# A change to a kernel

A Trainium2 kernel in raw Bass. Each change is traced through the code before it is run; then its result is given, and at the end why.

## The inputs

The reference program's inputs, by name, type and shape:

~~~text
x: float32 [16, 256, 256]
ctx_768: float32 [16, 120, 192]
mask_BxS_bf1: bool [16, 256]
mask_BxS2_bf1: bool [16, 120]
L0_xattn_Wq: float32 [256, 512]
L0_xattn_Wk: float32 [192, 512]
L0_xattn_Wv: float32 [192, 512]
L0_xattn_Wo: float32 [512, 256]
L0_xattn_bo: float32 [256]
L0_ffn_weight: float32 [256, 256]
L0_ffn_bias: float32 [256]
L1_xattn_w_q: float32 [256, 256]
L1_xattn_b_q: float32 [256]
L1_xattn_w_k: float32 [192, 256]
L1_xattn_b_k: float32 [256]
L1_xattn_w_v: float32 [192, 256]
L1_xattn_b_v: float32 [256]
L1_xattn_w_o: float32 [256, 256]
L1_xattn_b_o: float32 [256]
L1_ffn_gate_w: float32 [16, 256]
L1_ffn_expert_w: float32 [16, 256, 256]
L1_ffn_expert_b: float32 [16, 256]
L2_xattn_Wq: float32 [256, 1024]
L2_xattn_Wk: float32 [192, 1024]
L2_xattn_Wv: float32 [192, 1024]
L2_xattn_Wout: float32 [1024, 256]
L2_xattn_bout: float32 [256]
L2_ffn_ternary_weight: int32 [256, 256]
L2_ffn_bias: float32 [256]
L2_ffn_act_scale: float32 []
L3_xattn_Wq: float32 [256, 128]
L3_xattn_Wk: float32 [192, 128]
L3_xattn_Wv: float32 [192, 256]
L3_xattn_W_film_in: float32 [256, 512]
L3_xattn_b_film_in: float32 [512]
L3_xattn_W_film_out: float32 [256, 512]
L3_xattn_b_film_out: float32 [512]
L3_xattn_g_norm_in: float32 [256]
L3_xattn_b_norm_in: float32 [256]
L3_xattn_g_norm_out: float32 [256]
L3_xattn_b_norm_out: float32 [256]
L3_xattn_g_ffn: float32 [256]
L3_xattn_b_ffn: float32 [256]
L3_xattn_W1: float32 [256, 1024]
L3_xattn_b1: float32 [1024]
L3_xattn_W2: float32 [1024, 256]
L3_xattn_b2: float32 [256]
L3_xattn_log_dt: float32 [256]
L3_xattn_A_re: float32 [256, 64]
L3_xattn_A_im: float32 [256, 64]
L3_xattn_C_re: float32 [256, 64]
L3_xattn_C_im: float32 [256, 64]
L3_xattn_D_skip: float32 [256]
L3_xattn_mod_gate: float32 []
L3_ffn_Wr: float32 [8, 256]
L3_ffn_Wqkv: float32 [8, 256, 384]
L3_ffn_Wo: float32 [8, 128, 256]
~~~

## The kernel

This version passes the check below. Parts that the changes do not touch are left out, as marked.

~~~python
from contextlib import ExitStack
import numpy as np
import concourse.bass as bass
# ... lines 4 to 9 stand in the diff
ALU = mybir.AluOpType
ACT = mybir.ActivationFunctionType
AX = mybir.AxisListType
P = 128
B, S, D = 16, 256, 256
NCTX, DC = 120, 192
LANES = S // P
TILES = B * LANES
DK = D // P
CP = DC // 2
LN_EPS = 1e-5
ROUND = 1.5 * 2.0 ** 23
class Counter:
    def __init__(self, sem):
        self.sem, self.base = sem, 0
    def count(self, n):
        return self.base + n + 1
class Chain:
    def __init__(self, eng, sem):
        self.eng, self.sem, self.n = eng, sem, 0
    def restart(self):
        if self.n:
            self.eng.sem_clear(self.sem)
        self.n = 0
    def restart_always(self):
        self.eng.sem_clear(self.sem)
        self.n = 0
    def link(self, instruction):
        self.n += 1
        instruction.then_inc(self.sem, 1)
        self.eng.wait_ge(self.sem, self.n)
# ... lines 41 to 48 left out
class Whole:
    def __init__(self, nc, io, ctx):
        self.nc, self.io = nc, io
        self.x_res = ctx.enter_context(nc.sbuf_tensor("x_res", [P, TILES + 1, D], F32))
        self.ident = ctx.enter_context(nc.sbuf_tensor("ident", [P, P], F32))
        self.ident16 = ctx.enter_context(nc.sbuf_tensor("ident16", [P, P], BF16))
        self.ones = ctx.enter_context(nc.sbuf_tensor("ones", [P, P], F32))
# ... lines 56 to 58 left out
        self.mean_var = ctx.enter_context(nc.sbuf_tensor("mean_var", [P, LANES, 2], F32))
# ... lines 60 to 68 left out
    def lane(self, s):
        return self.psum[:, 4 * s:4 * s + 4, :]
    def advance(self, **events):
        for name, n in events.items():
            self.counters[name].base += n
LOOKED_BACK = ("x_updated", "kv_ready", "exped", "attn_ready", "gated_used", "prob_t_psum", "prob_t_ready",
               "prob_t_ready2", "film_out_ready", "xn_kept", "xn_t_psum", "gather_psum", "gather_kept", "rope_kept")
def load_x(nc, w):
    loaded = w.counter("inputs_loaded")
    for name in LOOKED_BACK:
        w.counter(name).base = 1
    with nc.Block() as block:
        @block.sync
        def _(sp):
# ... lines 83 to 85 left out
            step = TILES // 4
            for c in range(4):
                sp.dma_start(w.x_res[:, c * step:(c + 1) * step, :],
                             x_tiles[:, c * step:(c + 1) * step, :]).then_inc(loaded.sem, 16)
            sp.dma_start(w.ident[:, :], w.io["ident"]).then_inc(loaded.sem, 16)
            sp.wait_ge(loaded.sem, 16 * 5)
        @block.vector
        def _(dve):
            dve.memset(w.ones[:, :], 1.0)
            dve.memset(w.x_res[:, TILES, :], 0.0)
# ... lines 96 to 98 left out
            dve.tensor_copy(w.ident16[:, :], w.ident[:, :])
    loaded.base += 16 * 5
def store_x(nc, w, out):
    stored = w.counter("output_stored")
    with nc.Block() as block:
        @block.sync
        def _(sp):
            out_tiles = out.rearrange("b (l p) d -> p (b l) d", p=P)
            step = TILES // 4
            for c in range(4):
                sp.dma_start(out_tiles[:, c * step:(c + 1) * step, :],
                             w.x_res[:, c * step:(c + 1) * step, :]).then_inc(stored.sem, 16)
            sp.wait_ge(stored.sem, 16 * 4)
def layernorm_stats(dve, w, chain, u, s):
    chain.link(dve.bn_stats(w.stats[:, s, :], w.x_res[:, u, :]))
    dve.bn_aggr(w.mean_var[:, s, :], w.stats[:, s, :]).then_inc(w.counter("stats_ready").sem, 1)
def layernorm_rstd(pool, w, chain, u, s):
    pool.wait_ge(w.counter("stats_ready").sem, w.counter("stats_ready").count(u))
    chain.link(pool.tensor_tensor(w.rstd[:, s:s + 1], w.mean_var[:, s, 1:2], w.eps[:, 0:1], ALU.add))
    pool.tensor_tensor(w.rstd[:, s:s + 1], w.rstd[:, s:s + 1], w.neg_half[:, 0:1],
                       ALU.pow).then_inc(w.counter("rstd_ready").sem, 1)
def layernorm_apply(dve, w, xn, u, s):
    dve.wait_ge(w.counter("rstd_ready").sem, w.counter("rstd_ready").count(u))
    return dve.tensor_scalar(xn, w.x_res[:, u, :], w.mean_var[:, s, 0:1], w.rstd[:, s:s + 1],
                             ALU.subtract, ALU.mult)
def transpose_tile(pe, w, xn, bank, ident):
    for k in range(DK):
        last = pe.transpose(bank[:, k * P:(k + 1) * P], xn[:, k * P:(k + 1) * P], ident)
    return last
def attention_stage(tag, heads, dim, q_w, k_w, v_w, o_w, o_b, q_b=None, k_b=None, v_b=None):
# ... lines 129 to 132 left out
    scale = float(dim) ** -0.5
    def stage(nc, w, ctx):
        io = w.io
        def sb(name, shape, dt=F32):
            return ctx.enter_context(nc.sbuf_tensor(f"{tag}_{name}", shape, dt))
# ... lines 138 to 149 left out
        xn = sb("xn", [P, LANES, D])
        xn_t = sb("xn_t", [P, LANES, DK, P])
        q_t = sb("q_t", [P, LANES, parts, P])
        top = sb("top", [P, LANES, per, parts])
        total = sb("total", [P, LANES, per, parts])
# ... lines 155 to 160 left out
        loaded = w.counter("weights_loaded")
# ... lines 162 to 187 left out
        all_loaded = loaded.base + 16 * len(loads)
        sig = w.counter
        ctx_copied, kv_ready, kv_copied = sig("ctx_copied"), sig("kv_ready"), sig("kv_copied")
        xn_ready, xn_t_psum, xn_t_ready = sig("xn_ready"), sig("xn_t_psum"), sig("xn_t_ready")
        q_psum, q_ready = sig("q_psum"), sig("q_ready")
        scores_psum, shifted, exped = sig("scores_psum"), sig("shifted"), sig("exped")
        inverse_ready, normalised = sig("inverse_ready"), sig("normalised")
# ... lines 195 to 199 left out
        with nc.allow_non_contiguous_dma(reason="padded weights"), nc.Block() as block:
# ... lines 201 to 208 left out
            def _(pool):
# ... lines 210 to 217 left out
                with pool.Fori(0, B) as i:
# ... lines 219 to 223 left out
                    for s in range(LANES):
                        u = i * LANES + s
                        pool.wait_ge(inverse_ready.sem, inverse_ready.count(u))
                        pool.tensor_tensor(
                            prob[:, s, :, :, :], prob[:, s, :, :, :],
                            total[:, s, :, :].unsqueeze(3).to_broadcast([P, per, parts, NCTX]),
                            ALU.mult).then_inc(normalised.sem, 1)
# ... lines 231 to 279 left out
            def _(act):
                act.wait_ge(loaded.sem, all_loaded)
                with act.Fori(0, B) as i:
# ... lines 283 to 294 left out
                    for s in range(LANES):
                        u = i * LANES + s
                        act.wait_ge(shifted.sem, shifted.count(u))
                        act.activation(prob[:, s, :, :, :], prob[:, s, :, :, :], ACT.Exp,
                                       scale=scale).then_inc(exped.sem, 1)
# ... lines 300 to 306 left out
            def _(pe):
                pe.wait_ge(loaded.sem, all_loaded)
                with pe.Fori(0, B) as i:
# ... lines 310 to 334 left out
                    pe.wait_ge(kv_copied.sem, kv_copied.base + 2 * i + 2)
                    for s in range(LANES):
# ... lines 337 to 342 left out
                        last.then_inc(scores_psum.sem, 1)
                    for s in range(LANES):
                        pe.wait_ge(normalised.sem, normalised.count(i * LANES + s))
# ... lines 346 to 366 left out
        loaded.base = all_loaded
        if padded:
            cleared.base += 1
        w.advance(ctx_copied=B, kv_ready=B, kv_copied=2 * B)
# ... lines 371 to 375 left out
def quantised_stage(tag, prepare):
    per_token = tag == "int8"
    def stage(nc, w, ctx):
        io = w.io
        def sb(name, shape, dt=F32):
            return ctx.enter_context(nc.sbuf_tensor(f"{tag}_{name}", shape, dt))
# ... lines 382 to 385 left out
        xn = sb("xn", [P, LANES, D])
# ... lines 387 to 392 left out
        sig = w.counter
        xn_ready, xn_t_psum, xn_t_ready = sig("xn_ready"), sig("xn_t_psum"), sig("xn_t_ready")
        out_psum, x_updated, x_biased = sig("out_psum"), sig("x_updated"), sig("x_biased")
        with nc.Block() as block:
# ... lines 397 to 409 left out
            def _(dve):
                chain = Chain(dve, w.chains["dve"])
                with dve.Fori(0, B) as i:
                    for s in range(LANES):
                        layernorm_stats(dve, w, chain, i * LANES + s, s)
                    for s in range(LANES):
# ... lines 416 to 431 left out
                        dve.tensor_scalar(x_q[:, s, :], xn[:, s, :], 127.0, None,
                                          ALU.min).then_inc(xn_ready.sem, 1)
# ... lines 434 to 449 left out
            def _(act):
                with act.Fori(0, B) as i:
                    for s in range(LANES):
                        u = i * LANES + s
                        act.wait_ge(xn_t_psum.sem, xn_t_psum.count(u))
                        act.activation(x_qt[:, s, :, :],
                                       w.lane(s)[:, 0, 0:P].bitcast(BF16).rearrange("p (k t) -> p k t", t=P),
                                       ACT.Copy).then_inc(xn_t_ready.sem, 1)
            @block.tensor
            def _(pe):
                with pe.Fori(0, B) as i:
                    for s in range(LANES):
                        pe.wait_ge(xn_ready.sem, xn_ready.count(i * LANES + s))
                        transpose_tile(pe, w, x_q[:, s, :], w.lane(s)[:, 0, 0:P].bitcast(BF16),
                                       w.ident16[:, :]).then_inc(xn_t_psum.sem, 1)
                    for s in range(LANES):
                        u = i * LANES + s
                        pe.wait_ge(xn_t_ready.sem, xn_t_ready.count(u))
                        for k in range(DK):
                            last = pe.matmul(w.lane(s)[:, 1, 0:D], x_qt[:, s, k, :], w_t[:, k, :],
                                             start=(k == 0), stop=(k == DK - 1))
                        last.then_inc(out_psum.sem, 1)
        w.advance(**{name: TILES for name in (
            "stats_ready", "rstd_ready", "xn_ready", "xn_t_psum", "xn_t_ready", "out_psum",
            "x_updated", "x_biased")})
    return stage
def prepare_int8(nc, w, sb, w_t, w_scale, bias):
    weight = sb("weight", [P, DK, D])
# ... lines 478 to 481 left out
    loaded, quantised, turned = w.counter("weights_loaded"), w.counter("w_quantised"), w.counter("w_turned")
    all_loaded = loaded.base + 32
    with nc.Block() as block:
        @block.sync
        def _(sp):
            sp.dma_start(weight[:, :, :], w.io["L0_ffn_weight"].rearrange("(m p) n -> p m n", p=P)
# ... lines 488 to 491 left out
        def _(dve):
            chain = Chain(dve, w.chains["dve"])
            dve.wait_ge(loaded.sem, all_loaded)
            chain.link(dve.tensor_reduce(amax[:, :], weight[:, :, :], AX.X, ALU.max,
                                         apply_absolute_value=True))
            chain.link(dve.tensor_scalar(amax[:, :], amax[:, :], 1e-8, 1.0 / 127.0, ALU.max, ALU.mult))
            chain.link(dve.reciprocal(inverse[:, :], amax[:, :]))
            for m in range(DK):
                chain.link(dve.tensor_scalar(weight[:, m, :], weight[:, m, :], inverse[:, m:m + 1], ROUND,
                                             ALU.mult, ALU.add))
                chain.link(dve.tensor_scalar(weight[:, m, :], weight[:, m, :], ROUND, -128.0,
                                             ALU.subtract, ALU.max))
                chain.link(dve.tensor_scalar(w_q[:, m, :], weight[:, m, :], 127.0, None, ALU.min))
                chain.link(dve.tensor_scalar(diag[:, m, :], w.ident[:, :], amax[:, m:m + 1], None, ALU.mult))
            dve.engine_nop().then_inc(quantised.sem, 1)
            dve.wait_ge(turned.sem, turned.count(0))
# ... lines 508 to 510 left out
            chain.restart()
        @block.tensor
        def _(pe):
# ... lines 514 to 519 left out
            for m in range(DK):
                last = pe.matmul(w.psum[:, 1, m * P:(m + 1) * P], w.ones[:, :], diag[:, m, :],
                                 start=True, stop=True)
            last.then_inc(turned.sem, 1)
    loaded.base = all_loaded
    w.advance(w_quantised=1, w_turned=1)
def prepare_ternary(nc, w, sb, w_t, w_scale, bias):
    weight = sb("weight", [P, DK, D], I32)
    loaded = w.counter("weights_loaded")
    all_loaded = loaded.base + 48
    with nc.Block() as block:
        @block.sync
        def _(sp):
            sp.dma_start(weight[:, :, :], w.io["ternary_t"].rearrange("(k p) n -> p k n", p=P)
                         ).then_inc(loaded.sem, 16)
            sp.dma_start(bias[:, :], w.io["L2_ffn_bias"].partition_broadcast(P)).then_inc(loaded.sem, 16)
            sp.dma_start(w_scale[:, 0:1], w.io["act_scale"].partition_broadcast(P)).then_inc(loaded.sem, 16)
            sp.wait_ge(loaded.sem, all_loaded)
        @block.vector
        def _(dve):
            chain = Chain(dve, w.chains["dve"])
            dve.wait_ge(loaded.sem, all_loaded)
            chain.link(dve.tensor_scalar(w_scale[:, 0:1], w_scale[:, 0:1], 1e-5, None, ALU.max))
            chain.link(dve.reciprocal(w_scale[:, 1:2], w_scale[:, 0:1]))
            chain.link(dve.tensor_scalar(w_t[:, :, :], weight[:, :, :], -1.0, None, ALU.add))
            chain.restart()
    loaded.base = all_loaded
EXPERTS = 16
PAIRS = EXPERTS // 2
def experts_stage(nc, w, ctx):
    io = w.io
    def sb(name, shape, dt=F32):
# ... lines 552 to 561 stand in the diff
    best = sb("best", [P, LANES, 8])
    best_at = sb("best_at", [P, LANES, 8], U32)
    at = sb("at", [P, LANES, 2])
    pick = sb("pick", [P, LANES, 2, EXPERTS])
# ... lines 566 to 699 stand in the diff
    scale = 1.5 * float(dim) ** -0.5
    chunk = 4 * NCTX
    chunks = B // 4
    TURN = 4
    NORM_AT, TURN_AT, QUERY_AT = 2, 3, 5
    io = w.io
    def sb(name, shape, dt=F32):
        return ctx.enter_context(nc.sbuf_tensor(f"global_{name}", shape, dt))
    KEYS = B * NCTX
    KT = KEYS // P
    k_t = sb("k_t", [P, heads, KEYS])
    v = sb("v", [P, KT, inner])
    sig = w.counter
    loaded, projected, copied = sig("weights_loaded"), sig("kv_ready"), sig("kv_copied")
    with ExitStack() as once, nc.Block() as block:
        wk = once.enter_context(nc.sbuf_tensor("global_wk", [CP, 2, inner], F32))
        wv = once.enter_context(nc.sbuf_tensor("global_wv", [CP, 2, inner], F32))
        ctx_t = once.enter_context(nc.sbuf_tensor("global_ctx_t", [CP, 2, KEYS], F32))
        all_loaded = loaded.base + 48
        groups = [("k", h, c) for h in range(heads) for c in range(chunks)]
        groups += [("v", t, c) for t in range(KT) for c in range(inner // 512)]
        @block.sync
        def _(sp):
            for dst, src in ((wk[:, :, :], io["L2_xattn_Wk"].rearrange("(k p) n -> p k n", p=CP)),
                             (ctx_t[:, :, :], io["ctx_t"].rearrange("(k p) b j -> p k (b j)", p=CP)),
                             (wv[:, :, :], io["L2_xattn_Wv"].rearrange("(k p) n -> p k n", p=CP))):
                sp.dma_start(dst, src).then_inc(loaded.sem, 16)
# ... lines 727 to 752 left out
        def _(act):
            for n in range(1, len(groups), 2):
                act.wait_ge(projected.sem, projected.count(n))
                act.activation(*place(n), ACT.Copy).then_inc(sig("kv_copied2").sem, 1)
    loaded.base = all_loaded
    w.advance(kv_ready=len(groups), kv_copied=(len(groups) + 1) // 2, kv_copied2=len(groups) // 2)
    wq = sb("wq", [P, DK, inner])
    wo = sb("wo", [P, heads, D])
    xn = sb("xn", [P, D])
    xn_t = sb("xn_t", [P, DK, P])
    q_t = sb("q_t", [P, heads, P])
    top = sb("top", [P, chunks])
# ... lines 765 to 770 left out
    all_loaded = loaded.base + 32
    turns = [list(range(t * TURN, min((t + 1) * TURN, KT))) for t in range(chunks)]
    xn_ready, xn_t_psum, xn_t_ready = sig("xn_ready"), sig("xn_t_psum"), sig("xn_t_ready")
    q_psum, q_ready = sig("q_psum"), sig("q_ready")
    scores_psum, bias_ready, exped = sig("scores_psum"), sig("shifted"), sig("exped")
# ... lines 776 to 778 left out
    with nc.Block() as block:
# ... lines 780 to 785 left out
        def _(pool):
            chain = Chain(pool, w.chains["pool"])
            with pool.Fori(0, TILES + 1) as u:
                chain.restart_always()
                layernorm_rstd(pool, w, chain, u, 0)
            chain.restart_always()
        @block.vector
        def _(dve):
            chain = Chain(dve, w.chains["dve"])
            dve.wait_ge(loaded.sem, all_loaded)
            def maximum(n, h):
                for c in range(chunks):
                    dve.wait_ge(scores_psum.sem, scores_psum.count(n * chunks + c))
                    ins = dve.tensor_reduce(top[:, c:c + 1], w.psum[:, c, 0:chunk], AX.X, ALU.max)
                chain.link(ins)
                chain.link(dve.tensor_reduce(bias[:, h % 2:h % 2 + 1], top[:, :], AX.X, ALU.max))
                dve.tensor_scalar(bias[:, h % 2:h % 2 + 1], bias[:, h % 2:h % 2 + 1], -scale, None,
                                  ALU.mult).then_inc(bias_ready.sem, 1)
# ... lines 804 to 809 left out
            def output(u, h):
# ... lines 811 to 816 left out
                dve.scalar_tensor_tensor(w.x_res[:, u, :], w.psum[:, 7, 0:D], inverse[:, h % 2:h % 2 + 1],
                                         w.x_res[:, u, :], ALU.mult, ALU.add).then_inc(x_updated.sem, 1)
# ... lines 819 to 822 left out
            def normalise(u):
                layernorm_stats(dve, w, chain, u, 0)
                layernorm_apply(dve, w, xn[:, :], u, 0).then_inc(xn_ready.sem, 1)
# ... lines 826 to 850 left out
        def _(act):
            act.wait_ge(loaded.sem, all_loaded)
            def exponential(n, h):
                act.wait_ge(bias_ready.sem, bias_ready.count(n))
                for c in range(chunks):
                    act.activation(prob[:, h % 2, c * chunk:(c + 1) * chunk], w.psum[:, c, 0:chunk], ACT.Exp,
                                   bias=bias[:, h % 2:h % 2 + 1], scale=scale,
                                   accum_out=part_sum[:, h % heads, c:c + 1]).then_inc(exped.sem, 1)
            def normalised(u):
                act.wait_ge(xn_t_psum.sem, xn_t_psum.count(u))
                act.activation(xn_t[:, :, :], w.psum[:, 4, 0:D].rearrange("p (k t) -> p k t", t=P),
                               ACT.Copy).then_inc(xn_t_ready.sem, 1)
            normalised(0)
            exponential(0, 0)
            with act.Fori(0, TILES) as u:
                for h in range(heads):
                    n = u * heads + h
                    act.wait_ge(prob_t_psum.sem, prob_t_psum.count(n * chunks + 1))
                    act.activation(prob_t[:, 1, :, :], w.psum[:, 5, :].rearrange("p (k t) -> p k t", t=P),
                                   ACT.Copy).then_inc(odd_ready.sem, 1)
# ... lines 871 to 874 left out
                    act.activation(attn_t[:, h % 2, :], w.psum[:, 6, 0:P], ACT.Copy).then_inc(attn_ready.sem, 1)
        @block.tensor
        def _(pe):
            pe.wait_ge(loaded.sem, all_loaded)
            def scores(n, h, first=False):
                for c in range(chunks):
                    if not first:
                        pe.wait_ge(exped.sem, exped.count((n - 1) * chunks + c))
                    pe.matmul(w.psum[:, c, 0:chunk], q_t[:, h, :], k_t[:, h, c * chunk:(c + 1) * chunk],
                              start=True, stop=True).then_inc(scores_psum.sem, 1)
            def turn(n, h, t):
                if t == 0:
                    pe.wait_ge(exped.sem, exped.count(n * chunks + chunks - 1))
# ... lines 888 to 909 left out
            def normalised(u):
                pe.wait_ge(xn_ready.sem, xn_ready.count(u))
                transpose_tile(pe, w, xn[:, :], w.psum[:, 4, :], w.ident[:, :]).then_inc(xn_t_psum.sem, 1)
            def queries(u, c):
                pe.wait_ge(xn_t_ready.sem, xn_t_ready.count(u))
# ... lines 915 to 954 left out
    loaded.base = all_loaded
    n_heads = TILES * heads
    w.advance(**{name: TILES + 1 for name in ("stats_ready", "rstd_ready", "xn_ready", "xn_t_psum", "xn_t_ready")})
    w.advance(q_psum=2 * TILES + 2, q_ready=2 * TILES + 2, shifted=n_heads + 1)
    w.advance(scores_psum=(n_heads + 1) * chunks, exped=(n_heads + 1) * chunks)
    w.advance(**{name: n_heads for name in ("attn_psum", "attn_ready", "out_psum", "x_updated")})
    w.advance(prob_t_psum=n_heads * chunks, prob_t_ready=n_heads * 2, prob_t_ready2=n_heads * 2)
# ... lines 962 to 974 left out
FREQ = 2 * S
GROUP = P // SEQ_A
TWO_PI = 6.283185
def spectral_kernel(nc, w, ctx):
    io = w.io
    def keep(name, shape):
        return ctx.enter_context(nc.sbuf_tensor(f"ssm_{name}", shape, F32))
    by_cos, by_sin, by_last = (keep(n, [P, DK, D]) for n in ("by_cos", "by_sin", "by_last"))
    sig = w.counter
    loaded, gathered = sig("weights_loaded"), sig("lags_gathered")
    made, turned, spectra = sig("states_made"), sig("states_tanh"), sig("spectra_psum")
    lag_psum, lag_copied = sig("lag_psum"), sig("lag_copied")
    dve_done, act_done = sig("ssm_dve"), sig("ssm_act")
    with ExitStack() as once, nc.Block() as block:
        def sb(name, shape):
            return once.enter_context(nc.sbuf_tensor(f"ssm_{name}", shape, F32))
# ... lines 991 to 1000 left out
        n_loads = 12
        all_loaded = loaded.base + 16 * n_loads
# ... lines 1003 to 1017 left out
        def _(act):
# ... lines 1019 to 1026 left out
            for n, t in enumerate((sin, cos, half)):
                ins = act.activation(t[:, :], angle[:, n, :], ACT.Sin, scale=TWO_PI)
# ... lines 1029 to 1123 left out
    loaded.base = all_loaded
    gathered.base += 16 * GROUP
    w.advance(ssm_dve=4, ssm_act=7, states_made=1, lag_psum=1, lag_copied=1, spectra_psum=1)
    return by_cos, by_sin, by_last
def selective_stage(nc, w, ctx):
# ... lines 1129 to 1131 left out
    scale = float(dim) ** -0.5
    io = w.io
    by_cos, by_sin, by_last = spectral_kernel(nc, w, ctx)
    def sb(name, shape, dt=F32):
        return ctx.enter_context(nc.sbuf_tensor(f"sel_{name}", shape, dt))
# ... lines 1137 to 1143 left out
    gate = sb("gate", [P, 1])
# ... lines 1145 to 1161 left out
    top = sb("top", [P, heads, LANES])
    best = sb("best", [P, heads, LANES, 8])
    total = sb("total", [P, heads, LANES])
# ... lines 1165 to 1181 left out
    sig = w.counter
    loaded = sig("weights_loaded")
# ... lines 1184 to 1200 left out
    all_loaded = loaded.base + 16 * len(loads)
# ... lines 1202 to 1239 left out
    with nc.allow_non_contiguous_dma(reason="biases by partition"), nc.Block() as block:
# ... lines 1241 to 1281 left out
        def _(dve):
# ... lines 1283 to 1290 left out
            def stats(half, i, which, x):
                st, mean_var, _ = norms[half]
                for s in range(LANES):
                    ins = dve.bn_stats(st[:, s, :], x(s))
                link(ins)
                for s in range(LANES):
                    ins = dve.bn_aggr(mean_var[:, s, :], st[:, s, :])
                ins.then_inc(norm_events(half, i, which)[0].sem, 1)
            def normalise(half, i, which, x, to):
# ... lines 1300 to 1302 left out
                for s in range(LANES):
                    ins = dve.tensor_scalar(to[:, s, :], x(s), mean_var[:, s, 0:1], r[:, s:s + 1],
                                            ALU.subtract, ALU.mult)
                return ins
            def a(step, i, par):
# ... lines 1308 to 1322 left out
                if step == 3:
                    before(dve, "scores_psum", i)
                    shape = [P, heads, LANES, NCTX]
                    for s in range(LANES):
                        ins = dve.tensor_tensor(score[:, :, s, :], w.psum[:, 0:heads, s * NCTX:(s + 1) * NCTX],
# ... lines 1328 to 1334 left out
                    for turn in range(top_k // 8):
                        src = score if turn == 0 else rest
                        for hd, s in lanes:
                            ins = dve.max(best[:, hd, s, :], src[:, hd, s, :])
                        link(ins)
                        for hd, s in lanes:
                            ins = dve.match_replace(rest[:, hd, s, :], best[:, hd, s, :], src[:, hd, s, :],
                                                    -1.0e30)
                        link(ins)
                    dve.engine_nop().then_inc(c_["shifted"].sem, 1)
                if step == 4:
# ... lines 1346 to 1353 left out
                    for s in range(LANES):
                        ins = dve.tensor_scalar(mean[:, s, :], score[:, 0, s, :], total[:, 0, s:s + 1], None,
                                                ALU.mult)
                    link(ins)
                    for hd in range(1, heads):
                        for s in range(LANES):
                            ins = dve.scalar_tensor_tensor(mean[:, s, :], score[:, hd, s, :],
# ... lines 1361 to 1408 left out
        def _(act):
            act.wait_ge(loaded.sem, all_loaded)
            def a(step, i, par):
# ... lines 1412 to 1415 left out
                if step == 4:
                    before(act, "shifted", i)
                    act.activation(score[:, :, :, :], score[:, :, :, :], ACT.Exp, scale=scale)
                    act.activation(rest[:, :, :, :], rest[:, :, :, :], ACT.Exp,
                                   scale=scale).then_inc(c_["exped"].sem, 1)
# ... lines 1421 to 1431 left out
            def b(step, i, par):
# ... lines 1433 to 1436 left out
                if step == 3:
                    for c in range(4):
                        act.wait_ge(sig("hid_psum").sem, sig("hid_psum").count(i * 4 + c))
                        for m in range(2):
                            j = 2 * c + m
                            ins = act.activation(hid[:, j, :, :], w.psum[:, 4 + c, m * D:(m + 1) * D]
# ... lines 1443 to 1447 left out
        def _(pe):
            pe.wait_ge(loaded.sem, all_loaded)
            def a(step, i, par):
                if step == 0:
# ... lines 1452 to 1460 left out
                    for k in range(DK):
                        for s in range(LANES):
                            at = (k * LANES + s) * P
# ... lines 1464 to 1472 left out
                if step == 2:
                    before(pe, "kv_copied", i)
                    before(pe, "q_ready", i)
                    for s in range(LANES):
                        for hd in range(heads):
                            part = slice(hd * dim, (hd + 1) * dim)
                            last = pe.matmul(w.psum[:, hd, s * NCTX:(s + 1) * NCTX], q_t[part, s, :],
                                             k_t[part, :], start=True, stop=True)
                    last.then_inc(c_["scores_psum"].sem, 1)
                if step == 4:
# ... lines 1483 to 1492 left out
                    for n in range(2):
                        for s in range(LANES):
                            bank = w.psum[:, 2 * n + s, :]
# ... lines 1496 to 1499 left out
            def b(step, i, par):
# ... lines 1501 to 1516 left out
                if step == 2:
                    before(pe, "h_affine", i)
                    for k in range(DK):
                        for s in range(LANES):
                            at = (k * LANES + s) * P
# ... lines 1522 to 1543 left out
    loaded.base = all_loaded
    w.advance(**{name: B for name in once})
    w.advance(film_out_ready=B, hid_psum=4 * B, hid_ready=4 * B, stats_a=2 * B, rstd_a=2 * B, stats_b=2 * B,
              rstd_b=2 * B)
def chosen_attention_stage(nc, w, ctx):
    experts, slots, hp, rotate = 8, 32, 128, 64
    scale = float(hp) ** -0.5
    HALF = experts // 2
    GROUPS = 2
    io = w.io
    N = B * slots
    def sb(name, shape, dt=F32):
        return ctx.enter_context(nc.sbuf_tensor(f"cho_{name}", shape, dt))
# ... lines 1557 to 1565 left out
    iota = sb("iota", [P, slots])
# ... lines 1567 to 1571 left out
    best = sb("best", [P, 8])
    xn = sb("xn", [P, LANES, D])
    xn_t = sb("xn_t", [P, LANES, DK, P])
# ... lines 1575 to 1578 left out
    sig = w.counter
    loaded = sig("weights_loaded")
# ... lines 1581 to 1587 left out
    all_loaded = loaded.base + 16 * len(loads)
    xn_ready, xn_t_psum, xn_t_ready = sig("xn_ready"), sig("xn_t_psum"), sig("xn_t_ready")
    gate_psum, exped = sig("scores_psum"), sig("exped")
    stepped, turned = sig("choice_step"), sig("choice_turned")
# ... lines 1592 to 1680 left out
    loaded.base = all_loaded
    w.advance(choice_step=3, choice_turned=3)
# ... lines 1683 to 1727 left out
    w.advance(xn_kept=B, hot_ready=TILES, gather_psum=B, gather_kept=2 * B, rope_kept=2 * B)
# ... lines 1729 to 1774 left out
    w.advance(qkv_psum=experts, half_swapped=2 * experts, qkv_kept=experts, v_kept=experts)
# ... lines 1776 to 1778 left out
    top = sb("top", [P, GROUPS])
    total = sb("total", [P, GROUPS])
# ... lines 1781 to 1785 left out
    staged, scores_psum, shifted = sig("staged"), sig("scores_psum"), sig("shifted")
# ... lines 1787 to 1791 left out
    inverse_ready = sig("inverse_ready")
# ... lines 1793 to 1895 left out
    w.advance(staged=B)
# ... lines 1897 to 1917 left out
    last = np.cos(np.pi * t)
    with_last = sin.copy()
    with_last[:, 0] = last
    weight = np.where(f == 0, 1.0, 2.0) / FREQ
# ... lines 1922 to 1946 left out
    def turned(name, *axes):
        return np.ascontiguousarray(np.transpose(array(name), axes or None))
# ... lines 1949 to 1961 left out
    for part in ("A_re", "A_im", "C_re", "C_im"):
# ... lines 1963 to 1971 left out
    arrays, io = {}, {}
    for name, a in lay_out(inputs).items():
        arrays[f"in_{name}"] = a
        io[name] = nc.dram_tensor(f"in_{name}", a.shape, mybir.dt.from_np(a.dtype), kind="ExternalInput").ap()
# ... lines 1976 to 1979 left out
~~~

## The check

Each version is built for the chip and then run in the instruction-level simulator with its race detector on. The run must end, and the outputs must be finite and agree with the reference within bounds. A version can fail by a data race, a semaphore race, a deadlock, NaN or inf, wrong values, a read of memory that it has not written, or a refusal by the build. The simulator fills memory that was never written with NaN and refuses most reads of bytes that still belong to an earlier tile. The race detector takes semaphore waits and drains, with what follows from them, as order. Queue order serves between TensorE's matmuls and transposes, except in the row-tile case below; on another engine it does not order a compute instruction's write after an earlier compute instruction's read, whatever the distance. It also counts as data races, when nothing orders them, two engines on one PSUM bank and 32-partition quadrant, reads included; two matmuls from different row tiles of one tiling mode into one bank and quadrant; and two Pool instructions in which different Q7 cores both read or both write the same 16 partitions, the cores being counted from each operand's start partition. A wait on an engine's compute instruction covers its earlier compute instructions. Most reads of SBUF or PSUM bytes last written under another tensor's name are refused, padding included.

## Change 1, to the kernel above

~~~diff
--- before.py
+++ after.py
@@ -4,6 +4,7 @@
 from concourse import mybir
 F32 = mybir.dt.float32
 BF16 = mybir.dt.bfloat16
+F32R = mybir.dt.float32r
 I32 = mybir.dt.int32
 U32 = mybir.dt.uint32
 U8 = mybir.dt.uint8
@@ -552,10 +553,18 @@
         return ctx.enter_context(nc.sbuf_tensor(f"moe_{name}", shape, dt))
     gate = sb("gate", [P, DK, EXPERTS])
     we = sb("we", [P, DK, EXPERTS, D])
-    be = sb("be", [1, EXPERTS, D])
+    we_high = sb("we_high", [P, DK, EXPERTS, D], F32R)
+    we_low = sb("we_low", [P, DK, EXPERTS, D], F32R)
+    be = sb("be", [2, EXPERTS, D])
+    be_high = sb("be_high", [2, EXPERTS, D], F32R)
+    be_parts = sb("be_parts", [2, EXPERTS, D], F32R)
+    ones_r = sb("ones_r", [2, P], F32R)
+    is_low = sb("is_low", [2, 1])
     iota = sb("iota", [P, EXPERTS])
     xn = sb("xn", [P, LANES, D])
     xn_t = sb("xn_t", [P, LANES, DK, P])
+    xn_high = sb("xn_high", [P, LANES, DK, P], F32R)
+    xn_low = sb("xn_low", [P, LANES, DK, P], F32R)
     top = sb("top", [P, LANES])
     e = sb("e", [P, LANES, EXPERTS])
     total = sb("total", [P, LANES])
@@ -566,134 +575,191 @@
     weight = sb("weight", [P, LANES, EXPERTS])
     RING = 3
     gated = sb("gated", [P, RING, 2, D])
+    CUTS = 4
+    EC = EXPERTS // CUTS
     sig = w.counter
     loaded = sig("weights_loaded")
-    n_loads = 5
-    all_loaded = loaded.base + 16 * n_loads
+    few_loaded = loaded.base + 16 * 4
+    cut_loaded, high_ready, low_ready = sig("cut_loaded"), sig("we_high_ready"), sig("we_low_ready")
+    bias_ready = sig("expert_bias_ready")
     xn_ready, xn_t_psum, xn_t_ready = sig("xn_ready"), sig("xn_t_psum"), sig("xn_t_ready")
+    parts_ready = sig("xn_parts_ready")
     gate_psum, shifted, exped = sig("scores_psum"), sig("shifted"), sig("exped")
     weights_ready = sig("inverse_ready")
     expert_psum, gated_ready, gated_used = sig("expert_psum"), sig("gated_ready"), sig("gated_used")
+    STATS_AT, NORM_AT, TURN_AT, GATE_AT, SHIFT_AT, EXP_AT, PICK_AT = 0, 1, 2, 4, 4, 5, 6
     with nc.Block() as block:
         @block.sync
         def _(sp):
             sp.dma_start(gate[:, :, :], io["gate_t"].rearrange("(k p) e -> p k e", p=P)).then_inc(loaded.sem, 16)
-            for k in range(DK):
-                sp.dma_start(we[:, k, :, :], io["expert_t"][k * P:(k + 1) * P, :, :]).then_inc(loaded.sem, 16)
-            sp.dma_start(be[:, :, :], io["L1_ffn_expert_b"].rearrange("(a e) n -> a e n", a=1)
-                         ).then_inc(loaded.sem, 16)
             sp.dma_start(iota[:, :], io["iota"][0:EXPERTS].partition_broadcast(P)).then_inc(loaded.sem, 16)
-            sp.wait_ge(loaded.sem, all_loaded)
+            for row in range(2):
+                sp.dma_start(be[row:row + 1, :, :], io["L1_ffn_expert_b"].rearrange("(a e) n -> a e n", a=1)
+                             ).then_inc(loaded.sem, 16)
+            for c in range(CUTS):
+                for k in range(DK):
+                    sp.dma_start(we[:, k, c * EC:(c + 1) * EC, :],
+                                 io["expert_t"][k * P:(k + 1) * P, c * EC:(c + 1) * EC, :]
+                                 ).then_inc(cut_loaded.sem, 16)
+            sp.wait_ge(cut_loaded.sem, cut_loaded.base + 16 * CUTS * DK)
         @block.gpsimd
         def _(pool):
             chain = Chain(pool, w.chains["pool"])
+            def prepare(u, s):
+                layernorm_rstd(pool, w, chain, u, s)
+                pool.wait_ge(xn_t_ready.sem, xn_t_ready.count(u))
+                chain.link(pool.tensor_copy(xn_high[:, s, :, :], xn_t[:, s, :, :]))
+                pool.tensor_tensor(xn_low[:, s, :, :], xn_t[:, s, :, :], xn_high[:, s, :, :].bitcast(F32),
+                                   ALU.subtract).then_inc(parts_ready.sem, 1)
+            prepare(0, 0)
             with pool.Fori(0, B) as i:
+                chain.restart_always()
                 for s in range(LANES):
-                    layernorm_rstd(pool, w, chain, i * LANES + s, s)
-                chain.restart()
+                    prepare(i * LANES + s + 1, 1 - s)
+            chain.restart_always()
         @block.vector
         def _(dve):
             chain = Chain(dve, w.chains["dve"])
-            dve.wait_ge(loaded.sem, all_loaded)
+            dve.wait_ge(loaded.sem, few_loaded)
+            def shift(u, s):
+                logits = w.lane(s)[:, 0, 0:EXPERTS]
+                dve.wait_ge(gate_psum.sem, gate_psum.count(u))
+                chain.link(dve.tensor_reduce(top[:, s:s + 1], logits, AX.X, ALU.max))
+                dve.tensor_scalar(e[:, s, :], logits, top[:, s:s + 1], None, ALU.subtract
+                                  ).then_inc(shifted.sem, 1)
+            def pick_two(u, s):
+                dve.wait_ge(exped.sem, exped.count(u))
+                chain.link(dve.tensor_reduce(total[:, s:s + 1], e[:, s, :], AX.X, ALU.add))
+                chain.link(dve.reciprocal(total[:, s:s + 1], total[:, s:s + 1]))
+                chain.link(dve.max(best[:, s, :], e[:, s, :]))
+                chain.link(dve.max_index(best_at[:, s, :], best[:, s, :], e[:, s, :]))
+                chain.link(dve.tensor_copy(at[:, s, :], best_at[:, s, 0:2]))
+                for n in range(2):
+                    chain.link(dve.tensor_scalar(pick[:, s, n, :], iota[:, :], at[:, s, n:n + 1],
+                                                 best[:, s, n:n + 1], ALU.is_equal, ALU.mult))
+                chain.link(dve.tensor_tensor(weight[:, s, :], pick[:, s, 0, :], pick[:, s, 1, :], ALU.add))
+                dve.tensor_scalar(weight[:, s, :], weight[:, s, :], total[:, s:s + 1], None,
+                                  ALU.mult).then_inc(weights_ready.sem, 1)
+            def add_pair(u, s, p):
+                n = u * PAIRS + p
+                if p > 0:
+                    dve.wait_ge(gated_used.sem, gated_used.count(n - 1))
+                dve.wait_ge(gated_ready.sem, gated_ready.count(n))
+                slot = (s * PAIRS + p) % RING
+                chain.link(dve.tensor_tensor(w.x_res[:, u, :], w.x_res[:, u, :], gated[:, slot, 0, :], ALU.add))
+                dve.tensor_tensor(w.x_res[:, u, :], w.x_res[:, u, :], gated[:, slot, 1, :],
+                                  ALU.add).then_inc(gated_used.sem, 1)
+            layernorm_stats(dve, w, chain, 0, 0)
+            dve.tensor_scalar(is_low[:, :], w.ident[0:2, 1:2], -1.0, None, ALU.mult)
+            dve.tensor_copy(ones_r[:, :], w.ones[0:2, :])
+            chain.link(dve.tensor_copy(be_high[:, :, :], be[:, :, :]))
+            dve.scalar_tensor_tensor(be_parts[:, :, :], be_high[:, :, :].bitcast(F32), is_low[:, :], be[:, :, :],
+                                     ALU.mult, ALU.add).then_inc(bias_ready.sem, 1)
+            layernorm_apply(dve, w, xn[:, 0, :], 0, 0).then_inc(xn_ready.sem, 1)
+            shift(0, 0)
+            for c in range(CUTS):
+                dve.wait_ge(high_ready.sem, high_ready.count(c))
+                part = (slice(None), slice(None), slice(c * EC, (c + 1) * EC), slice(None))
+                dve.tensor_tensor(we_low[part], we[part], we_high[part].bitcast(F32), ALU.subtract
+                                  ).then_inc(low_ready.sem, 1)
+            pick_two(0, 0)
+            chain.restart_always()
             with dve.Fori(0, B) as i:
-                for s in range(LANES):
-                    layernorm_stats(dve, w, chain, i * LANES + s, s)
-                for s in range(LANES):
-                    u = i * LANES + s
-                    layernorm_apply(dve, w, xn[:, s, :], u, s).then_inc(xn_ready.sem, 1)
-                for s in range(LANES):
-                    u = i * LANES + s
-                    logits = w.lane(s)[:, 0, 0:EXPERTS]
-                    dve.wait_ge(gate_psum.sem, gate_psum.count(u))
-                    chain.link(dve.tensor_reduce(top[:, s:s + 1], logits, AX.X, ALU.max))
-                    dve.tensor_scalar(e[:, s, :], logits, top[:, s:s + 1], None,
-                                      ALU.subtract).then_inc(shifted.sem, 1)
-                for s in range(LANES):
-                    u = i * LANES + s
-                    dve.wait_ge(exped.sem, exped.count(u))
-                    chain.link(dve.tensor_reduce(total[:, s:s + 1], e[:, s, :], AX.X, ALU.add))
-                    chain.link(dve.reciprocal(total[:, s:s + 1], total[:, s:s + 1]))
-                    chain.link(dve.max(best[:, s, :], e[:, s, :]))
-                    chain.link(dve.max_index(best_at[:, s, :], best[:, s, :], e[:, s, :]))
-                    chain.link(dve.tensor_copy(at[:, s, :], best_at[:, s, 0:2]))
-                    for n in range(2):
-                        chain.link(dve.tensor_scalar(pick[:, s, n, :], iota[:, :], at[:, s, n:n + 1],
-                                                     best[:, s, n:n + 1], ALU.is_equal, ALU.mult))
-                    chain.link(dve.tensor_tensor(weight[:, s, :], pick[:, s, 0, :], pick[:, s, 1, :], ALU.add))
-                    dve.tensor_scalar(weight[:, s, :], weight[:, s, :], total[:, s:s + 1], None,
-                                      ALU.mult).then_inc(weights_ready.sem, 1)
+                chain.restart_always()
                 for s in range(LANES):
                     u = i * LANES + s
                     for p in range(PAIRS):
-                        n = u * PAIRS + p
-                        if p > 0:
-                            dve.wait_ge(gated_used.sem, gated_used.count(n - 1))
-                        dve.wait_ge(gated_ready.sem, gated_ready.count(n))
-                        slot = (s * PAIRS + p) % RING
-                        chain.link(dve.tensor_tensor(w.x_res[:, u, :], w.x_res[:, u, :],
-                                                     gated[:, slot, 0, :], ALU.add))
-                        ins = dve.tensor_tensor(w.x_res[:, u, :], w.x_res[:, u, :], gated[:, slot, 1, :],
-                                                ALU.add)
-                        ins.then_inc(gated_used.sem, 1)
-                chain.restart()
+                        add_pair(u, s, p)
+                        if p == STATS_AT:
+                            layernorm_stats(dve, w, chain, u + 1, 1 - s)
+                        if p == NORM_AT:
+                            layernorm_apply(dve, w, xn[:, 1 - s, :], u + 1, 1 - s).then_inc(xn_ready.sem, 1)
+                        if p == SHIFT_AT:
+                            shift(u + 1, 1 - s)
+                        if p == PICK_AT:
+                            pick_two(u + 1, 1 - s)
+            chain.restart_always()
         @block.scalar
         def _(act):
+            def turned(u, s):
+                act.wait_ge(xn_t_psum.sem, xn_t_psum.count(u))
+                act.activation(xn_t[:, s, :, :], w.lane(s)[:, 0, 0:D].rearrange("p (k t) -> p k t", t=P),
+                               ACT.Copy).then_inc(xn_t_ready.sem, 1)
+            def exponential(u, s):
+                act.wait_ge(shifted.sem, shifted.count(u))
+                act.activation(e[:, s, :], e[:, s, :], ACT.Exp).then_inc(exped.sem, 1)
+            def gate_pair(u, s, p):
+                n = u * PAIRS + p
+                local = s * PAIRS + p
+                act.wait_ge(expert_psum.sem, expert_psum.count(n))
+                back = RING if local >= RING else local % RING + 1
+                act.wait_ge(gated_used.sem, gated_used.count(n - back))
+                for h in range(2):
+                    x = 2 * p + h
+                    last = act.activation(gated[:, local % RING, h, :],
+                                          w.lane(s)[:, 1 + p % 3, h * D:(h + 1) * D], ACT.Relu,
+                                          scale=weight[:, s, x:x + 1])
+                last.then_inc(gated_ready.sem, 1)
+            turned(0, 0)
+            for c in range(CUTS):
+                act.wait_ge(cut_loaded.sem, cut_loaded.base + 16 * DK * (c + 1))
+                part = (slice(None), slice(None), slice(c * EC, (c + 1) * EC), slice(None))
+                act.activation(we_high[part], we[part], ACT.Copy).then_inc(high_ready.sem, 1)
+            exponential(0, 0)
             with act.Fori(0, B) as i:
-                for s in range(LANES):
-                    u = i * LANES + s
-                    act.wait_ge(xn_t_psum.sem, xn_t_psum.count(u))
-                    act.activation(xn_t[:, s, :, :], w.lane(s)[:, 0, 0:D].rearrange("p (k t) -> p k t", t=P),
-                                   ACT.Copy).then_inc(xn_t_ready.sem, 1)
-                for s in range(LANES):
-                    u = i * LANES + s
-                    act.wait_ge(shifted.sem, shifted.count(u))
-                    act.activation(e[:, s, :], e[:, s, :], ACT.Exp).then_inc(exped.sem, 1)
                 for s in range(LANES):
                     u = i * LANES + s
                     act.wait_ge(weights_ready.sem, weights_ready.count(u))
                     for p in range(PAIRS):
-                        n = u * PAIRS + p
-                        local = s * PAIRS + p
-                        act.wait_ge(expert_psum.sem, expert_psum.count(n))
-                        back = RING if local >= RING else local % RING + 1
-                        act.wait_ge(gated_used.sem, gated_used.count(n - back))
-                        for h in range(2):
-                            x = 2 * p + h
-                            last = act.activation(gated[:, local % RING, h, :],
-                                                  w.lane(s)[:, 1 + p % 3, h * D:(h + 1) * D], ACT.Relu,
-                                                  scale=weight[:, s, x:x + 1])
-                        last.then_inc(gated_ready.sem, 1)
+                        gate_pair(u, s, p)
+                        if p == TURN_AT:
+                            turned(u + 1, 1 - s)
+                        if p == EXP_AT:
+                            exponential(u + 1, 1 - s)
         @block.tensor
         def _(pe):
-            pe.wait_ge(loaded.sem, all_loaded)
+            def normalised(u, s):
+                pe.wait_ge(xn_ready.sem, xn_ready.count(u))
+                transpose_tile(pe, w, xn[:, s, :], w.lane(s)[:, 0, :], w.ident[:, :]).then_inc(xn_t_psum.sem, 1)
+            def logits(u, s):
+                pe.wait_ge(xn_t_ready.sem, xn_t_ready.count(u))
+                for k in range(DK):
+                    last = pe.matmul(w.lane(s)[:, 0, 0:EXPERTS], xn_t[:, s, k, :], gate[:, k, :],
+                                     start=(k == 0), stop=(k == DK - 1))
+                last.then_inc(gate_psum.sem, 1)
+            normalised(0, 0)
+            pe.wait_ge(loaded.sem, few_loaded)
+            logits(0, 0)
+            pe.wait_ge(bias_ready.sem, bias_ready.count(0))
+            pe.wait_ge(high_ready.sem, high_ready.count(CUTS - 1))
+            pe.wait_ge(low_ready.sem, low_ready.count(CUTS - 1))
             with pe.Fori(0, B) as i:
                 for s in range(LANES):
-                    pe.wait_ge(xn_ready.sem, xn_ready.count(i * LANES + s))
-                    transpose_tile(pe, w, xn[:, s, :], w.lane(s)[:, 0, :],
-                                   w.ident[:, :]).then_inc(xn_t_psum.sem, 1)
-                for s in range(LANES):
-                    pe.wait_ge(xn_t_ready.sem, xn_t_ready.count(i * LANES + s))
-                    for k in range(DK):
-                        last = pe.matmul(w.lane(s)[:, 0, 0:EXPERTS], xn_t[:, s, k, :], gate[:, k, :],
-                                         start=(k == 0), stop=(k == DK - 1))
-                    last.then_inc(gate_psum.sem, 1)
-                for s in range(LANES):
                     u = i * LANES + s
+                    pe.wait_ge(parts_ready.sem, parts_ready.count(u))
                     for p in range(PAIRS):
-                        n = u * PAIRS + p
                         bank = w.lane(s)[:, 1 + p % 3, :]
                         if p >= 3:
-                            pe.wait_ge(gated_ready.sem, gated_ready.count(n - 3))
+                            pe.wait_ge(gated_ready.sem, gated_ready.count(u * PAIRS + p - 3))
+                        pe.matmul(bank, ones_r[:, :], be_parts[:, 2 * p:2 * p + 2, :], start=True, stop=False)
                         for k in range(DK):
-                            pe.matmul(bank, xn_t[:, s, k, :], we[:, k, 2 * p:2 * p + 2, :],
-                                      start=(k == 0), stop=False)
-                        pe.matmul(bank, w.ones[0:1, :], be[:, 2 * p:2 * p + 2, :], start=False,
-                                  stop=True).then_inc(expert_psum.sem, 1)
-    loaded.base = all_loaded
-    w.advance(**{name: TILES for name in (
-        "stats_ready", "rstd_ready", "xn_ready", "xn_t_psum", "xn_t_ready", "scores_psum", "shifted",
-        "exped", "inverse_ready")})
-    w.advance(expert_psum=TILES * PAIRS, gated_ready=TILES * PAIRS, gated_used=TILES * PAIRS)
+                            pair = (slice(None), k, slice(2 * p, 2 * p + 2), slice(None))
+                            pe.matmul(bank, xn_low[:, s, k, :], we_high[pair], start=False, stop=False)
+                            pe.matmul(bank, xn_high[:, s, k, :], we_low[pair], start=False, stop=False)
+                            last = pe.matmul(bank, xn_high[:, s, k, :], we_high[pair], start=False,
+                                             stop=(k == DK - 1))
+                        last.then_inc(expert_psum.sem, 1)
+                        if p == TURN_AT:
+                            normalised(u + 1, 1 - s)
+                        if p == GATE_AT:
+                            logits(u + 1, 1 - s)
+    loaded.base = few_loaded
+    cut_loaded.base += 16 * CUTS * DK
+    w.advance(**{name: TILES + 1 for name in (
+        "stats_ready", "rstd_ready", "xn_ready", "xn_t_psum", "xn_t_ready", "xn_parts_ready", "scores_psum",
+        "shifted", "exped", "inverse_ready")})
+    w.advance(expert_psum=TILES * PAIRS, gated_ready=TILES * PAIRS, gated_used=TILES * PAIRS,
+              we_high_ready=CUTS, we_low_ready=CUTS, expert_bias_ready=1)
 def global_attention_stage(nc, w, ctx):
     heads, dim = 8, 128
     inner = heads * dim
~~~

### Trace

1. The hunks, in order.
 - `F32R` alias added.
 - New SBUF tensors: `we_high`, `we_low`, `be` with two rows, `be_high`, `be_parts`, `ones_r`, `is_low`, `xn_high`, `xn_low`.
 - Constants `CUTS=4`, `EC=4`, the `*_AT` positions, and counters `cut_loaded`, `we_high_ready`, `we_low_ready`, `expert_bias_ready`, `xn_parts_ready`.
 - sync: four small loads on `loaded`, eight weight loads on `cut_loaded`.
 - gpsimd: `prepare`, one tile ahead, splitting `xn_t` into high and low.
 - vector: prologue for tile 0, then `add_pair` interleaved with the next tile's stats, apply, shift and pick.
 - scalar: `turned`, four `we_high` copies, `exponential`, `gate_pair`.
 - tensor: transpose and gate of tile u+1 inside tile u, seven matmuls per pair in banks 1..3 of the lane.
 - `advance` by TILES + 1 for ten counters.

2. Space per partition. `we`, `we_high`, `we_low`: 3 × 32768 = 98304 B. `be`, `be_high`, `be_parts`: 3 × 16384 = 49152. `x_res`: 33 × 1024 = 33792. `xn`, `xn_t`, `xn_high`, `xn_low`: 8192. `gated`: 6144. Identities, ones and `ones_r`: 1792. These sum to 197376, plus small tensors. The Trainium skill (SBUF) gives about 208 KiB usable, 212992 B, so some 15 KB remain. Some shared tensors are in left-out lines, so the exact total cannot be formed.

3. Bias arithmetic. `is_low` is `-ident[0:2, 1]` = (0, -1). `be_parts` row 0 is `be` rounded, row 1 is `be - be_high`. With `ones_r` of two rows the matmul adds both. `is_low` and `ones_r` are issued before the linked `be_high` copy, whose wait covers them; PE waits `bias_ready`. `few_loaded` is 4 × 16 for gate, iota and two `be` rows: the full total, so that wait is exact. The f32r operands are written as F32R by ACT, DVE or Pool and read back through `bitcast(F32)`; no printed rule refuses this.

4. Counts at the ends. Pool prepares tile 0, then `i * LANES + s + 1` = 1..32, 33 in all. DVE, ACT and PE do the same 33 for their tile-ahead parts, matching TILES + 1. Tile 32 reads `x_res[:, 32, :]`, set to 0.0 in `load_x`; its logits are 0 and exponentials 1, so it stays finite.

5. Could the loop lock up? Tile 0: DVE adds pair 0, then stats(1); Pool makes rstd; DVE adds pair 1, then applies(1). PE after pair 2 transposes(1). ACT after gating pair 2 copies `xn_t`. PE pair 3 needs `gated_ready` of pair 0, pair 4 that of pair 1, then logits(1). DVE after pair 4 shifts, ACT after pair 5 exponentiates, DVE after pair 6 picks. Each wait points at something issued without needing the waiter. A middle tile u=5 (s=1) has the same pattern with lanes exchanged; tile 31 ends with `weights_ready` of 32 unused. No cycle.

6. Does `xn_high[:, 1-s]` get overwritten while PE reads it for tile u-1? Pool waits `xn_t_ready.count(u+1)`; ACT waited `xn_t_psum.count(u+1)`; PE issued that transpose after pair 2 of tile u, behind all of tile u-1. TensorE matmuls complete in program order, so the chain holds. `xn_t` overwritten by ACT: PE had waited `parts_ready.count(u)`, which also covers Pool's reads for u-1. Closed.

7. PSUM. `gated_ready.count(u * PAIRS + p - 3)` covers reuse within a tile. For p < 3, lane s banks were last read in tile u-2, and PE waited on pair 4 of tile u-1 since. Bank 0 of lane 1-s was last read by `shift(u-1)`, earlier on DVE than the apply that raises `xn_ready.count(u+1)`. Slots: local 0 reuses slot 0 of local 15, waiting n-1; locals 1 and 2 wait n-2 and n-3, both local 15. Closed.

8. DVE's own rewrites. `mean_var` is rewritten after DVE waited `gate_psum` of the earlier tile, which follows its apply. `total` and `pick` are rewritten after `gated_ready`, which ACT raises after `weights_ready`. The chain semaphores are cleared by their own engine right after the last link waited. Closed.

9. The chunked weight load. sync issues eight DMAs with nothing between them: `sp.dma_start(we[:, k, c * EC:(c + 1) * EC, :], ...).then_inc(cut_loaded.sem, 16)`. ACT waits `act.wait_ge(cut_loaded.sem, cut_loaded.base + 16 * DK * (c + 1))`, that is base + 32, 64, 96, 128. Does base + 32 mean that the two DMAs of cut 0 have landed?

10. All eight may be in flight, and together they add 128. The value 32 can come from both DMAs of cut 0, from partial counts of several DMAs, or from one of cut 0 and one of cut 1. The Trainium skill (DMA engines) states that completion is not FIFO per issuing engine, and that with DMAs in flight on one semaphore a wait for 16·(k+1) can pass before DMA k has fully landed. sync itself waits only at the end for all 128, so no wait separates the issues. Only base + 128, the c = 3 wait, is exact.

11. What follows at c = 0: `act.activation(we_high[part], we[part], ACT.Copy)` reads `we[:, :, 0:4, :]` behind a wait that other DMAs' increments can meet. DVE's `we_low` waits `high_ready` and inherits the same gap. The previous version waited only for the full sum of its loads, as do the printed waits of `load_x` and `prepare_ternary`, so this intermediate wait is new.

12. Weighing. The ambiguous wait stands in the prologue, before the loop, and does not depend on values. It shows as a semaphore race at base + 32; the unordered read of `we` is its consequence, a data race on the same lines. Space, deadlock and arithmetic faults found no support. The expected first report is the wait that different DMA increments can meet, with a data race as the alternative label.

Verdict before the run: it fails with a semaphore race (chance of passing: 8 in 100).

### Result

The version failed with a semaphore race.

~~~text
SemaphoreRace: Activation (I-1339) waits for semaphore $137 cut_loaded >= 32, which can be met by SP (I-1029) (incremented it to 16), SP (I-1030) (incremented it to 32) and also by SP (I-1035) (incremented it to 112), SP (I-1036) (incremented it to 128): on hardware the wait may pass after either.
~~~

## Trying a fix

Steps 9 to 11 found this fault. Activation (I-1339) is the c = 0 wait, `cut_loaded` >= 32. SP's I-1029 and I-1030 raise $137 to 16 and 32 in the simulated order, but I-1035 and I-1036, counted at 112 and 128, can supply the same increments.

~~~diff
--- before.py
+++ after.py
@@ -581,5 +581,6 @@
     loaded = sig("weights_loaded")
     few_loaded = loaded.base + 16 * 4
-    cut_loaded, high_ready, low_ready = sig("cut_loaded"), sig("we_high_ready"), sig("we_low_ready")
+    cut_loaded = [sig(f"cut_loaded{c}") for c in range(CUTS)]
+    high_ready, low_ready = sig("we_high_ready"), sig("we_low_ready")
     bias_ready = sig("expert_bias_ready")
     xn_ready, xn_t_psum, xn_t_ready = sig("xn_ready"), sig("xn_t_psum"), sig("xn_t_ready")
@@ -601,6 +602,7 @@
                     sp.dma_start(we[:, k, c * EC:(c + 1) * EC, :],
                                  io["expert_t"][k * P:(k + 1) * P, c * EC:(c + 1) * EC, :]
-                                 ).then_inc(cut_loaded.sem, 16)
-            sp.wait_ge(cut_loaded.sem, cut_loaded.base + 16 * CUTS * DK)
+                                 ).then_inc(cut_loaded[c].sem, 16)
+            for cut in cut_loaded:
+                sp.wait_ge(cut.sem, cut.base + 16 * DK)
         @block.gpsimd
         def _(pool):
@@ -703,5 +705,5 @@
             turned(0, 0)
             for c in range(CUTS):
-                act.wait_ge(cut_loaded.sem, cut_loaded.base + 16 * DK * (c + 1))
+                act.wait_ge(cut_loaded[c].sem, cut_loaded[c].base + 16 * DK)
                 part = (slice(None), slice(None), slice(c * EC, (c + 1) * EC), slice(None))
                 act.activation(we_high[part], we[part], ACT.Copy).then_inc(high_ready.sem, 1)
@@ -755,5 +757,6 @@
                             logits(u + 1, 1 - s)
     loaded.base = few_loaded
-    cut_loaded.base += 16 * CUTS * DK
+    for cut in cut_loaded:
+        cut.base += 16 * DK
     w.advance(**{name: TILES + 1 for name in (
         "stats_ready", "rstd_ready", "xn_ready", "xn_t_psum", "xn_t_ready", "xn_parts_ready", "scores_psum",
~~~

Each cut gets its own counter, raised only by its two DMAs, so base + 32 is its full total and no other cut can meet it. All eight loads may still be in flight together. The patch takes three more semaphores and no SBUF tensor; that the left-out `counter` creates new names is likely, as `cut_loaded` itself was new. The order in the loop was traced without a gap, but a fault hidden behind this first report remains possible. Chance of passing: 84 in 100.

The patched version passed the check.

The run confirms that a semaphore for each cut, with a wait for both of its DMAs, removes the reported race, and no second fault showed in the simulator; the patched version was not run on a chip. The patch cures the fault. All eight loads may still overlap, and no part of the change is given up. The guess about the left-out `counter`, marked as likely, held: the new names were accepted.

## Why change 1 failed

The rule, which follows from the Trainium skill's DMA page, is that among DMAs issued on one semaphore with nothing between them, a wait proves that one has landed only when it equals the full sum that they can add to that semaphore. Before the change, DVE and PE waited for `all_loaded`, the total of all five loads.

On a chip the result could be wrong: the copy into `we_high` could read parts of `we` that had not landed, and `we_low` would inherit them (not run).

The trace in hindsight. Steps 9 and 10 hold and decided the case. The message names only the wait at 32; those at 64 and 96 fail by step 10's arithmetic, though no run reported them.

Step 2's sum recounts to 197376 B, leaving about 15,400 B of about 212,800 B, but the total rested on left-out tensors. The failing version got as far as a race report with instruction ids, so space was no obstacle. The patched version keeps the f32r operands, Pool's copy into `xn_high`, the tile-ahead loop and the counts by TILES + 1. Its pass supports steps 3 to 8 in the simulator.

To carry over. When one bulk load is cut into chunks so that a consumer can start early, check that each intermediate wait equals the full sum of every DMA that may be in flight on that semaphore. A partial sum of what the DMAs in flight together add to one semaphore identifies no particular chunk; a DMA issued only after the wait, or after the DMAs that the wait counts have landed, cannot disturb it.
